# A change to a kernel

A Trainium2 kernel in raw Bass. Each change is traced through the code before it is run; then its result is given, and at the end why.

## The inputs

The reference program's inputs, by name, type and shape:

~~~text
x: float32 [8, 128, 256]
ctx_2048: float32 [8, 128, 256]
mask_BxS2_bk0: bool [8, 128]
g_xattn: float32 [2]
g_ffn: float32 [2]
L0_ffn_gate_w: float32 [256, 8]
L0_ffn_gate_b: float32 [8]
L0_ffn_w1: float32 [8, 256, 1024]
L0_ffn_b1: float32 [8, 1024]
L0_ffn_w2: float32 [8, 1024, 256]
L0_ffn_b2: float32 [8, 256]
L1_ffn_gate_w: float32 [64, 256]
L1_ffn_experts_w1: float32 [64, 176, 256]
L1_ffn_experts_w2: float32 [64, 256, 176]
L1_ffn_shared_gate_up: float32 [704, 256]
L1_ffn_shared_down: float32 [256, 352]
~~~

## The kernel

This version passes the check below. Parts that the changes do not touch are left out, as marked.

~~~python
import concourse.bass as bass
from concourse import mybir
from contextlib import ExitStack
F32 = mybir.dt.float32
F32R = mybir.dt.float32r
U8 = mybir.dt.uint8
ALU = mybir.AluOpType
ACT = mybir.ActivationFunctionType
AX_X = mybir.AxisListType.X
P = 128
B, S, D = 8, 128, 256
KD = D // P
TOK = B * S
HALF = TOK // 2
PAIRS = B // 2
E0, F0, TOP0 = 8, 1024, 2
E1, I1, TOP1, SH1 = 64, 176, 6, 352
EPS = 1e-5
NEG = -1e30
ROUNDS = 8
CH0 = F0 // P
EPR0 = E0 // ROUNDS
EPR1 = E1 // ROUNDS
# ... lines 24 to 29 stand in the diff
LAST = STEPS0 + STEPSH + STEPS1
WB_SH = CH0 * ROUNDS
WB1 = WB_SH + 2 * SHC
CREDIT = 2
def loads_before(layer, slot):
# ... lines 35 to 43 stand in the diff
        def sem(name):
            return stack.enter_context(nc.semaphore(name))
        xs = sb("xs", [P, B, D])
        xn = sb("xn", [P, B, D])
        xn_t = sb("xn_t", [P, KD, TOK])
        xt_hi = sb("xt_hi", [P, KD, TOK], F32R)
        xt_lo = sb("xt_lo", [P, KD, TOK], F32R)
        ctx_sb = sb("ctx_sb", [P, B, D])
        ctx_tsb = sb("ctx_tsb", [P, B, KD, S])
        mask_sb = sb("mask_sb", [P, B, S], U8)
# ... lines 54 to 60 left out
        row_inv = sb("row_inv", [P, B])
        row_gain = sb("row_gain", [P, B])
        stats = sb("stats", [P, B, 6])
        mean_var = sb("mean_var", [P, B, 2])
        std = sb("std", [P, B])
        rstd = sb("rstd", [P, B])
        gate_sb = [sb("gate0_sb", [P, KD, E0]), sb("gate1_sb", [P, KD, E1])]
        gate_b_sb = sb("gate_b_sb", [P, E0])
# ... lines 69 to 108 stand in the diff
        xn_turned, xn_t_ready, xt_hi_ready, xt_lo_ready = (sem(n) for n in ("xn_turned", "xn_t_ready", "xt_hi_ready", "xt_lo_ready"))
# ... lines 110 to 170 stand in the diff
            sp.wait_ge(stored, 16 * PAIRS)
        @block.gpsimd
        def _(pool):
            pool.memset(zero[:], 0.0).then_inc(const_ready, 1)
            pool.memset(ident[:], 0.0).then_inc(const_ready, 1)
            pool.wait_ge(const_ready, 2)
            pool.affine_select(out=ident[:], in_=ident[:], compare_op=ALU.not_equal, fill=1.0, base=0,
                               pattern=[[-1, P]], channel_multiplier=1).then_inc(const_ready, 1)
            pool.memset(scratch[:, 0:1], 0.0).then_inc(act_done, CREDIT)
            pool.memset(scratch[:, 1:2], 0.0).then_inc(mult_done, CREDIT)
            pool.memset(scratch[:, 2:3], 0.0).then_inc(down_done, CREDIT)
            pool.memset(scratch[:, 3:4], 0.0).then_inc(lo_done, CREDIT)
            def split(t, loads, block_no, free_after):
                pool.wait_ge(w_in[t], 16 * loads)
                if free_after is not None:
                    pool.wait_ge(down_done, free_after)
                pool.tensor_tensor(w_hi[:, t, :], stage[:, t, :], zero[:].broadcast_to([P, 2 * D]), ALU.add).then_inc(split_hi, 1)
                pool.wait_ge(split_hi, block_no + 1)
                pool.tensor_tensor(w_lo[:, t, :], stage[:, t, :], w_hi[:, t, :].bitcast(F32), ALU.subtract
# ... lines 190 to 203 stand in the diff
                    free = after_step(2 * ((ROUNDS - 1) * CH0 + t) + 1)
                else:
                    free = None
                split(t, loads_before(1, t) + 1, WB1 + t, free)
            with pool.Fori(1, ROUNDS) as i:
                for t in range(CH1):
                    split(t, i + (loads_before(1, t) + 1), i * CH1 + (WB1 + t),
                          (i - 1) * (2 * CH1) + after_step(BASE1 + 2 * t + 1))
        @block.tensor
        def _(pe):
            def turn_norm(n):
                for q in range(PAIRS):
                    for b in (2 * q, 2 * q + 1):
                        pe.wait_ge(xn_ready, (0, 1, 3)[n] * B + b + 1)
                        for k in range(KD):
                            m = nc.tensor.transpose(ps_t[q][:, k * 2 * S + (b % 2) * S:k * 2 * S + (b % 2 + 1) * S],
                                                    xn[:, b, k * P:(k + 1) * P], ident[:])
# ... lines 221 to 226 left out
            def up(dst, t, half, first_col):
                for k in range(KD):
                    m = three(dst, (w_hi, w_lo), lambda w: w[:, t, first_col + k * P:first_col + (k + 1) * P],
                              (xt_hi, xt_lo), lambda v: v[:, k, half * HALF:(half + 1) * HALF], k == 0, k == KD - 1)
                return m
            def down(t, half, start, stop):
                for d in range(KD):
                    m = three(ps_o[2 * d + half][:], (w_hi, w_lo), lambda w: w[:, t, D + d * P:D + (d + 1) * P],
                              (hid_hi, hid_lo), lambda v: v[:, half, :], start, stop)
                m.then_inc(down_done, 1)
            def up_step(half, t, step, block_no):
                if half == 0:
# ... lines 239 to 248 stand in the diff
                wbase = 0 if layer == 0 else WB1
                steps = 2 * chunks
                for s in range(steps):
                    ahead = s + 2
                    wrap = ahead >= steps
                    t, half = (ahead % steps) // 2, s % 2
                    if not (last and wrap):
# ... lines 256 to 290 stand in the diff
                pe.wait_ge(score1_ready, b + 1)
                for k in range(KD):
                    m = nc.tensor.matmul(ps_o[b // 2][:, (b % 2) * D:(b % 2 + 1) * D], ctx_tsb[:, b, k, :],
                                         score1[:, b % 2, k * D:(k + 1) * D], start=(k == 0), stop=(k == KD - 1))
                m.then_inc(read1_ready, 1)
            def turn_output(layer):
                pe.wait_ge(y_ready_act, 2 * (layer + 1))
                pe.wait_ge(y_ready_dve, 2 * (layer + 1))
                for b in range(B):
                    for d in range(KD):
                        m = nc.tensor.transpose(ps_t[b // 2][:, (b % 2) * D + d * P:(b % 2) * D + (d + 1) * P],
                                                y_t[:, d, b * S:(b + 1) * S], ident[:])
# ... lines 303 to 306 left out
            pe.wait_ge(ctx_t_in, 16)
            for b in range(B):
                pe.wait_ge(xn_t_ready, b // 2 + 1)
                for k in range(KD):
                    m = nc.tensor.matmul(ps_o[b // 4][:, (b % 4) * S:(b % 4 + 1) * S], xn_t[:, k, b * S:(b + 1) * S],
# ... lines 312 to 314 left out
            for b in range(B):
                pe.wait_ge(probs_ready, b + 1)
                m = nc.tensor.transpose(ps_o[2 + b // 4][:, (b % 4) * S:(b % 4 + 1) * S], probs[:, b, :], ident[:])
                if b % 4 == 3:
                    m.then_inc(probs_turned, 1)
            pe.wait_ge(ctx_in, 16)
            for b in range(B):
                pe.wait_ge(probs_t_ready, b // 4 + 1)
# ... lines 323 to 337 stand in the diff
                pe.wait_ge(xn_ready, 2 * B + b + 1)
                if b >= 4:
                    pe.wait_ge(score1_ready, b - 3)
                for k in range(KD):
                    m = nc.tensor.matmul(ps_t[b % 4][:, k * D:(k + 1) * D], xn[:, b, k * P:(k + 1) * P],
                                         ctx_sb[:, b, :], start=True, stop=True)
                m.then_inc(score1_done, 1)
                if b >= 1:
# ... lines 346 to 394 stand in the diff
                    nc.scalar.activation(y_t[:, 0, half * HALF:(half + 1) * HALF], ps_o[half][:], ACT.Copy,
                                         scale=tanh_g[:, 2 + layer:3 + layer]).then_inc(y_ready_act, 1)
            act.dma_start(mask_sb[:], mask.partition_broadcast(P)).then_inc(small_in, 16)
            act.dma_start(gains[:, 0:2], g_xattn.partition_broadcast(P)).then_inc(small_in, 16)
            act.dma_start(gains[:, 2:4], g_ffn.partition_broadcast(P)).then_inc(small_in, 16)
            root(0)
            act.wait_ge(small_in, 16 * 8)
            nc.scalar.activation(tanh_g[:], gains[:], ACT.Tanh).then_inc(gains_ready, 1)
            take_turned(0)
            for b in range(B):
                act.wait_ge(max_ready, b // 4 + 1)
                nc.scalar.activation(probs[:, b, :], masked[:, b, :], ACT.Exp, bias=neg_max[:, b:b + 1],
                                     scale=float(D) ** -0.5, accum_out=row_sum[:, b:b + 1]).then_inc(probs_ready, 1)
            for g in range(2):
                act.wait_ge(probs_turned, g + 1)
                nc.scalar.activation(probs_t[:, 4 * g:4 * g + 4, :].rearrange("p b s -> p (b s)"), ps_o[2 + g][:],
# ... lines 411 to 420 stand in the diff
                for s in range(2 * CH0):
                    step(s % 2, i * (2 * CH0) + s, ACT.Gelu_apprx_tanh, b1_round[:, s // 2:s // 2 + 1])
            outputs(0)
            root(2)
            for b in range(B):
                act.wait_ge(score1_done, b + 1)
                if b >= 2:
                    act.wait_ge(read1_ready, b - 1)
                nc.scalar.activation(score1[:, b % 2, :], ps_t[b % 4][:], ACT.Sigmoid, scale=float(S) ** -0.5
# ... lines 430 to 438 stand in the diff
            outputs(1)
        @block.vector
        def _(dve):
            count = [0]
            def link(ins):
                count[0] += 1
# ... lines 445 to 480 stand in the diff
                else:
# ... lines 482 to 524 stand in the diff
                    nc.vector.tensor_scalar(y_t[:, 1, half * HALF:(half + 1) * HALF], ps_o[2 + half][:],
                                            tanh_g[:, 2 + layer:3 + layer], None, ALU.mult).then_inc(y_ready_dve, 1)
                for q in range(PAIRS):
                    dve.wait_ge(y_turned, PAIRS * layer + q + 1)
                    pair = xs[:, 2 * q:2 * q + 2, :].rearrange("p b d -> p (b d)")
                    m = nc.vector.tensor_tensor(pair, ps_t[q][:], pair, ALU.add)
                    m.then_inc(out_ready, 1)
                dve.wait_ge(out_ready, PAIRS * (layer + 1))
            nc.vector.memset(masked, NEG)
            nc.vector.memset(pext[0][:], -1.0)
# ... lines 535 to 544 stand in the diff
                dve.wait_ge(score0_ready, g + 1)
                part = masked[:, 4 * g:4 * g + 4, :]
                link(nc.vector.copy_predicated(part, mask_sb[:, 4 * g:4 * g + 4, :],
                                               ps_o[g][:].rearrange("p (b s) -> p b s", b=4)))
                link(nc.vector.tensor_reduce(row_max[:, 4 * g:4 * g + 4], part, AX_X, ALU.max))
                nc.vector.tensor_scalar(neg_max[:, 4 * g:4 * g + 4], row_max[:, 4 * g:4 * g + 4], -float(D) ** -0.5, None,
                                        ALU.mult).then_inc(max_ready, 1)
            dve.wait_ge(probs_ready, B)
            link(nc.vector.reciprocal(row_inv[:], row_sum[:]))
            dve.wait_ge(gains_ready, 1)
            link(nc.vector.scalar_tensor_tensor(row_gain[:], row_inv[:], tanh_g[:, 0:1], valid_u8[:], ALU.mult, ALU.mult))
            for b in range(B):
                dve.wait_ge(read0_ready, 2 * (b // 2) + 2)
                m = nc.vector.scalar_tensor_tensor(xs[:, b, :], ps_t[b // 2][:, (b % 2) * D:(b % 2 + 1) * D],
# ... lines 559 to 570 stand in the diff
                dve.wait_ge(read1_ready, 2 * (b // 2) + 2)
                m = nc.vector.scalar_tensor_tensor(xs[:, b, :], ps_o[b // 2][:, (b % 2) * D:(b % 2 + 1) * D],
# ... lines 573 to 586 stand in the diff
    import concourse.bacc as bacc
    from concourse.bass_utils import run_bass_kernel_spmd
    a = {k: np.ascontiguousarray(v) for k, v in inputs.items()}
    def up_layout(rows):
        return rows.reshape(-1, P, KD, P).transpose(0, 3, 2, 1).reshape(-1, P, D)
    def padded(rows):
# ... lines 593 to 600 stand in the diff
        "ctx_t": a["ctx_2048"].reshape(B, S, KD, P).transpose(3, 0, 2, 1),
        "mask": a["mask_BxS2_bk0"],
        "g_xattn": a["g_xattn"],
        "g_ffn": a["g_ffn"],
        "gate0": a["L0_ffn_gate_w"].reshape(KD, P, E0).transpose(1, 0, 2),
        "gate0_b": a["L0_ffn_gate_b"],
        "w0": np.concatenate([up_layout(a["L0_ffn_w1"].transpose(0, 2, 1).reshape(E0 * F0, D)),
                              a["L0_ffn_w2"].reshape(-1, P, D)], axis=2),
        "b1": a["L0_ffn_b1"].reshape(-1, P).T,
        "b2": a["L0_ffn_b2"],
        "gate1": a["L1_ffn_gate_w"].reshape(E1, KD, P).transpose(2, 1, 0),
        "w1": np.concatenate([up_layout(a["L1_ffn_experts_w1"].reshape(E1 * I1, D)),
# ... lines 613 to 619 stand in the diff
    for name, v in arrays.items():
        arrays[name] = v = np.ascontiguousarray(v)
        args[name] = nc.dram_tensor(f"in_{name}", v.shape, mybir.dt.from_np(v.dtype), kind="ExternalInput").ap()
    out = nc.dram_tensor("out_x", (B, S, D), F32, kind="ExternalOutput").ap()
    flamingo_kernel(nc, **args, out=out)
    r = run_bass_kernel_spmd(nc, [{f"in_{k}": v for k, v in arrays.items()}], core_ids=[0])
    return r.results[0]["out_x"]
~~~

## The check

Each version is built for the chip and then run in the instruction-level simulator with its race detector on. The run must end, and the outputs must be finite and agree with the reference within bounds. A version can fail by a data race, a semaphore race, a deadlock, NaN or inf, wrong values, a read of memory that it has not written, or a refusal by the build. The simulator fills memory that was never written with NaN and refuses most reads of bytes that still belong to an earlier tile.

## Change 1, to the kernel above

~~~diff
--- before.py
+++ after.py
@@ -24,6 +24,9 @@
 CH1 = EPR1 * I1 // P
 SHC = -(-SH1 // P)
 SLOTS = CH1
+CSLOTS = 4
+SPAN0 = CH0 // 2
+COMB_AT = 3
 STEPS0, STEPSH, STEPS1 = 2 * CH0 * ROUNDS, 2 * SHC, 2 * CH1 * ROUNDS
 BASE_SH = STEPS0
 BASE1 = STEPS0 + STEPSH
@@ -35,9 +38,19 @@
     if layer == 0:
         return 0
     return (ROUNDS if slot < CH0 else 0) + (1 if slot < 2 * SHC else 0)
+def pieces(t):
+    found, row = [], t * P
+    while row < (t + 1) * P:
+        expert = row // I1
+        end = min((expert + 1) * I1, (t + 1) * P)
+        found.append((expert, row - t * P, end - t * P))
+        row = end
+    return found
+def spread_loads(slot, chunks):
+    return sum(len(pieces(t)) for t in range(chunks) if t % CSLOTS == slot)
 def flamingo_kernel(nc, x, ctx, ctx_t, mask, g_xattn, g_ffn, gate0, gate0_b, w0, b1, b2,
-                    gate1, w1, w_shared, sel_rows, out):
-    comb_rows = nc.dram_tensor("comb_rows", (2, 2, E1, TOK), F32).ap()
+                    gate1, w1, w_shared, out):
+    comb_rows = nc.dram_tensor("comb_rows", (2, E1, TOK), F32).ap()
     with ExitStack() as stack:
         def sb(name, shape, dt=F32):
             return stack.enter_context(nc.sbuf_tensor(name, shape, dt))
@@ -69,40 +82,34 @@
         b1_sb = sb("b1_sb", [P, WB_SH])
         b1_round = sb("b1_round", [P, CH0])
         b2_sb = sb("b2_sb", [E0, D])
-        sel_f = sb("sel_f", [2 * EPR1, CH1, P])
-        sel = sb("sel", [2 * EPR1, CH1, P], F32R)
-        ones_f = sb("ones_f", [2, P])
-        ones2 = sb("ones2", [2, P], F32R)
         stage = sb("stage", [P, SLOTS, 2 * D])
         w_hi = sb("w_hi", [P, SLOTS, 2 * D], F32R)
         w_lo = sb("w_lo", [P, SLOTS, 2 * D], F32R)
-        act_out = sb("act_out", [P, 2, HALF])
-        hid = sb("hid", [P, 2, HALF])
         hid_hi = sb("hid_hi", [P, 2, HALF], F32R)
         hid_lo = sb("hid_lo", [P, 2, HALF], F32R)
         y_t = sb("y_t", [P, KD, TOK])
         masked = y_t[:, 0, :].rearrange("p (b s) -> p b s", b=B)
         probs = y_t[:, 1, :].rearrange("p (b s) -> p b s", b=B)
-        probs_t = hid[:].rearrange("p h (b s) -> p (h b) s", s=S)
-        score1 = act_out
+        shared_act = y_t[:, 0, :].rearrange("p (h t) -> p h t", h=2)
+        shared_hid = y_t[:, 1, :].rearrange("p (h t) -> p h t", h=2)
+        probs_t = sb("probs_t", [P, B, S])
+        score1 = sb("score1", [P, 2, 2 * D])
         logit = sb("logit", [P, B * E1])
         expo = sb("expo", [P, B * E1])
         pext = [sb("pext0", [P, B, E0 + 8 - TOP0]), sb("pext1", [P, B, E1 + 8 - TOP1])]
         prep = [sb("prep0", [P, B, E0 + 8 - TOP0]), sb("prep1", [P, B, E1 + 8 - TOP1])]
         top8 = sb("top8", [P, B, 8])
         comb = sb("comb", [P, B, E1])
-        comb_t = sb("comb_t", [E0, TOK])
-        comb_hi = sb("comb_hi", [E1, TOK], F32R)
-        comb_lo = sb("comb_lo", [E1, TOK], F32R)
-        comb_next = sb("comb_next", [2 * EPR1, TOK])
-        comb_cur = sb("comb_cur", [2 * EPR1, TOK], F32R)
+        comb_t = sb("comb_t", [E1, TOK])
+        comb_b = sb("comb_b", [P, CSLOTS, TOK])
         zero = sb("zero", [P, 1])
         scratch = sb("scratch", [P, 4])
         ps_h = [stack.enter_context(nc.psum_tensor(f"ps_h{i}", [P, HALF], F32)) for i in range(2)]
-        ps_c = [stack.enter_context(nc.psum_tensor(f"ps_c{i}", [P, HALF], F32)) for i in range(2)]
+        ps_a = [stack.enter_context(nc.psum_tensor(f"ps_a{i}", [P, HALF], F32)) for i in range(2)]
         ps_o = [stack.enter_context(nc.psum_tensor(f"ps_o{i}", [P, HALF], F32)) for i in range(4)]
-        ps_t = ps_h + ps_c
-        x_in, ctx_in, ctx_t_in, small_in, sel_in = (sem(n) for n in ("x_in", "ctx_in", "ctx_t_in", "small_in", "sel_in"))
+        ps_t = ps_h + ps_a
+        x_in = [sem(f"x_in{q}") for q in range(PAIRS)]
+        ctx_in, ctx_t_in, small_in = (sem(n) for n in ("ctx_in", "ctx_t_in", "small_in"))
         const_ready = sem("const_ready")
         vec = sem("vec")
         gains_ready, var_ready, std_ready, xn_ready = (sem(n) for n in ("gains_ready", "var_ready", "std_ready", "xn_ready"))
@@ -110,61 +117,82 @@
         score0_ready, max_ready, probs_ready, probs_turned, probs_t_ready, read0_ready = (
             sem(n) for n in ("score0_ready", "max_ready", "probs_ready", "probs_turned", "probs_t_ready", "read0_ready"))
         score1_done, score1_ready, read1_ready, read1_used = (sem(n) for n in ("score1_done", "score1_ready", "read1_ready", "read1_used"))
-        logits_done, shifted_ready, expo_ready, comb_ready, comb_turned, comb_t_ready, comb_split, comb_out = (
-            sem(n) for n in ("logits_done", "shifted_ready", "expo_ready", "comb_ready", "comb_turned", "comb_t_ready", "comb_split", "comb_out"))
+        logits_done, shifted_ready, expo_ready, comb_ready, comb_turned, comb_t_ready, comb_out = (
+            sem(n) for n in ("logits_done", "shifted_ready", "expo_ready", "comb_ready", "comb_turned", "comb_t_ready", "comb_out"))
         w_in = [sem(f"w_in{t}") for t in range(SLOTS)]
-        w_split, comb_in, comb_copied = sem("w_split"), sem("comb_in"), sem("comb_copied")
-        up_done, sel_done, act_done, mult_done, hi_done, lo_done, down_done = (
-            sem(n) for n in ("up_done", "sel_done", "act_done", "mult_done", "hi_done", "lo_done", "down_done"))
+        w_split = sem("w_split")
+        comb_in = [sem(f"comb_in{c}") for c in range(CSLOTS)]
+        up_done, linear_done, act_done, mult_done, hi_done, lo_done, down_done = (
+            sem(n) for n in ("up_done", "linear_done", "act_done", "mult_done", "hi_done", "lo_done", "down_done"))
         y_ready_act, y_ready_dve, y_turned, out_ready, stored = (
             sem(n) for n in ("y_ready_act", "y_ready_dve", "y_turned", "out_ready", "stored"))
         split_hi, bias_ready = sem("split_hi"), sem("bias_ready")
         block = stack.enter_context(nc.Block())
         @block.sync
         def _(sp):
-            for q in range(4):
-                sp.dma_start(xs[:, 2 * q:2 * q + 2, :], x[2 * q:2 * q + 2].rearrange("b s d -> s b d")).then_inc(x_in, 16)
+            for q in range(PAIRS):
+                sp.dma_start(xs[:, 2 * q:2 * q + 2, :], x[2 * q:2 * q + 2].rearrange("b s d -> s b d")).then_inc(x_in[q], 16)
             sp.dma_start(ctx_tsb[:], ctx_t).then_inc(ctx_t_in, 16)
             sp.dma_start(ctx_sb[:], ctx.rearrange("b s d -> s b d")).then_inc(ctx_in, 16)
             for dst, src in ((gate_sb[0][:], gate0), (gate_sb[1][:], gate1), (gate_b_sb[:], gate0_b.partition_broadcast(P)),
                              (b1_sb[:], b1), (b2_sb[:], b2)):
                 sp.dma_start(dst, src).then_inc(small_in, 16)
-            sp.dma_start(sel_f[:], sel_rows).then_inc(sel_in, 16)
-            def load_weights(source, layer, i, t, block_no):
-                if block_no is not None:
-                    sp.wait_ge(w_split, block_no + 1)
-                sp.dma_start(stage[:, t, :], source[i, t]).then_inc(w_in[t], 16)
-            def load_comb(layer, n, source_round, epr):
-                if n is not None:
-                    sp.wait_ge(comb_copied, n)
-                for half in range(2):
-                    sp.dma_start(comb_next[half * epr:(half + 1) * epr, :],
-                                 comb_rows[layer, half].rearrange("(r e) t -> r e t", e=epr)[source_round]
-                                 ).then_inc(comb_in, 16)
+            def load_weights(block, t, split_no):
+                if split_no is not None:
+                    sp.wait_ge(w_split, split_no)
+                sp.dma_start(stage[:, t, :], block).then_inc(w_in[t], 16)
+            def spread0(i, part, steps_done):
+                if steps_done is not None:
+                    sp.wait_ge(mult_done, steps_done)
+                sp.dma_start(comb_b[:, part, :], comb_rows[0, i].partition_broadcast(P)).then_inc(comb_in[part], 16)
+            def spread1(i, t, steps_done):
+                if steps_done is not None:
+                    sp.wait_ge(mult_done, steps_done)
+                for expert, first, end in pieces(t):
+                    sp.dma_start(comb_b[first:end, t % CSLOTS, :],
+                                 comb_rows1[i, expert].partition_broadcast(end - first)).then_inc(comb_in[t % CSLOTS], 16)
+            def round0(i, first, last):
+                for t in range(CH0):
+                    if t % SPAN0 == 0:
+                        spread0(i, t // SPAN0, None if first else
+                                (i - 1) * (2 * CH0) + (2 * (t + SPAN0) + CREDIT))
+                    if not last:
+                        load_weights(w0_v[i + 1, t], t, i * CH0 + (t + 1))
+                    elif t < 2 * SHC:
+                        load_weights(w_shared[t], t, i * CH0 + (t + 1))
+                    else:
+                        load_weights(w1_v[0, t], t, i * CH0 + (t + 1))
+            def round1(i, first, last):
+                for t in range(CH1):
+                    if t >= CSLOTS:
+                        free = i * (2 * CH1) + (BASE1 + 2 * (t - CSLOTS + 1) + CREDIT)
+                    elif first:
+                        free = STEPS0 + CREDIT
+                    else:
+                        before = max(u for u in range(CH1) if u % CSLOTS == t)
+                        free = (i - 1) * (2 * CH1) + (BASE1 + 2 * (before + 1) + CREDIT)
+                    spread1(i, t, free)
+                    if not last:
+                        load_weights(w1_v[i + 1, t], t, i * CH1 + (WB1 + t + 1))
             w0_v = w0.rearrange("(i t) p n -> i t p n", t=CH0)
             w1_v = w1.rearrange("(i t) p n -> i t p n", t=CH1)
+            comb_rows1 = comb_rows[1].rearrange("(i e) t -> i e t", e=EPR1)
             for t in range(CH0):
-                load_weights(w0_v, 0, 0, t, None)
+                load_weights(w0_v[0, t], t, None)
+            for t in range(CH0, CH1):
+                load_weights(w1_v[0, t], t, None)
+            sp.wait_ge(comb_out, 16)
+            round0(0, True, False)
+            with sp.Fori(1, ROUNDS - 1) as i:
+                round0(i, False, False)
+            round0(ROUNDS - 1, False, True)
+            for t in range(2 * SHC):
+                load_weights(w1_v[0, t], t, WB_SH + t + 1)
             sp.wait_ge(comb_out, 32)
-            load_comb(0, None, 0, EPR0)
-            with sp.Fori(1, ROUNDS) as i:
-                for t in range(CH0):
-                    load_weights(w0_v, 0, i, t, (i - 1) * CH0 + t)
-                    if t == 0:
-                        load_comb(0, i, i, EPR0)
-            for j in range(2 * SHC):
-                sp.wait_ge(w_split, (ROUNDS - 1) * CH0 + j + 1)
-                sp.dma_start(stage[:, j, :], w_shared[j]).then_inc(w_in[j], 16)
-            for t in list(range(2 * SHC, CH1)) + list(range(2 * SHC)):
-                before = WB_SH + t if t < 2 * SHC else ((ROUNDS - 1) * CH0 + t if t < CH0 else None)
-                load_weights(w1_v, 1, 0, t, before)
-            sp.wait_ge(comb_out, 64)
-            load_comb(1, ROUNDS, 0, EPR1)
-            with sp.Fori(1, ROUNDS) as i:
-                for t in range(CH1):
-                    load_weights(w1_v, 1, i, t, (i - 1) * CH1 + t + WB1)
-                    if t == 0:
-                        load_comb(1, i + ROUNDS, i, EPR1)
+            round1(0, True, False)
+            with sp.Fori(1, ROUNDS - 1) as i:
+                round1(i, False, False)
+            round1(ROUNDS - 1, False, True)
             for q in range(PAIRS):
                 sp.wait_ge(out_ready, PAIRS + q + 1)
                 sp.dma_start(out[2 * q:2 * q + 2].rearrange("b s d -> s b d"), xs[:, 2 * q:2 * q + 2, :]).then_inc(stored, 16)
@@ -190,14 +218,22 @@
                                    ).then_inc(w_split, 1)
             def after_step(step):
                 return step + 1 + CREDIT
+            def lower_half(n):
+                for q in range(PAIRS):
+                    pool.wait_ge(xt_hi_ready, PAIRS * n + q + 1)
+                    cols = slice(q * 2 * S, (q + 1) * 2 * S)
+                    pool.tensor_tensor(xt_lo[:, :, cols], xn_t[:, :, cols], xt_hi[:, :, cols].bitcast(F32),
+                                       ALU.subtract).then_inc(xt_lo_ready, 1)
             for t in range(CH0):
                 split(t, 1, t, None)
+            lower_half(0)
             with pool.Fori(1, ROUNDS) as i:
                 for t in range(CH0):
                     split(t, i + 1, i * CH0 + t, (i - 1) * (2 * CH0) + after_step(2 * t + 1))
             for j in range(2 * SHC):
                 split(j, ROUNDS + 1, WB_SH + j, after_step(2 * ((ROUNDS - 1) * CH0 + j) + 1))
-            for n, t in enumerate(range(CH1)):
+            lower_half(1)
+            for t in range(CH1):
                 if t < 2 * SHC:
                     free = after_step(BASE_SH + 2 * (t % SHC) + 1)
                 elif t < CH0:
@@ -239,10 +275,6 @@
                     pe.wait_ge(w_split, block_no + 1)
                 pe.wait_ge(act_done, step + 1)
                 up(ps_h[half][:], t, half, 0).then_inc(up_done, 1)
-            def select(half, lhs, rounds_copied, rows):
-                pe.wait_ge(comb_copied, rounds_copied)
-                nc.tensor.matmul(ps_c[half][:], lhs, comb_cur[0:rows, half * HALF:(half + 1) * HALF],
-                                 start=True, stop=True).then_inc(sel_done, 1)
             def round_steps(layer, i, last):
                 chunks = CH0 if layer == 0 else CH1
                 base = 0 if layer == 0 else BASE1
@@ -256,35 +288,24 @@
                         up_step(half, t, i * steps + (base + ahead), i * chunks + (wbase + ahead // 2))
                     pe.wait_ge(lo_done, i * steps + (base + s + 1 + CREDIT))
                     down(s // 2, half, False, last and s >= steps - 2)
-                    if last and wrap:
-                        continue
-                    if layer == 1:
-                        select(half, sel[:, t, :], i + (ROUNDS + 1 + (1 if wrap else 0)), 2 * EPR1)
-                    elif t == 0:
-                        select(half, ones2[:], i + 2, 2 * EPR0)
             def rounds(layer):
-                base, wbase = (0, 0) if layer == 0 else (BASE1, WB1)
-                for half in range(2):
-                    up_step(half, 0, base + half, wbase)
-                    if layer == 0:
-                        select(half, ones2[:], 1, 2 * EPR0)
-                    else:
-                        select(half, sel[:, 0, :], ROUNDS + 1, 2 * EPR1)
                 with pe.Fori(0, ROUNDS - 1) as i:
                     round_steps(layer, i, False)
                 round_steps(layer, ROUNDS - 1, True)
-            def router(layer):
+            def logits(layer, bank):
                 experts = (E0, E1)[layer]
                 for b in range(B):
                     pe.wait_ge(xn_t_ready, PAIRS * (layer + 1) + b // 2 + 1)
                     for k in range(KD):
-                        m = nc.tensor.matmul(ps_o[0][:, b * experts:(b + 1) * experts],
+                        m = nc.tensor.matmul(bank[:, b * experts:(b + 1) * experts],
                                              xn_t[:, k, b * S:(b + 1) * S], gate_sb[layer][:, k, :],
                                              start=(k == 0), stop=(k == KD - 1))
                 m.then_inc(logits_done, 1)
+            def turn_comb(layer, banks):
+                experts = (E0, E1)[layer]
                 pe.wait_ge(comb_ready, layer + 1)
                 for b in range(B):
-                    m = nc.tensor.transpose(ps_o[1 + b // 4][0:experts, (b % 4) * S:(b % 4 + 1) * S],
+                    m = nc.tensor.transpose(banks[b // 4][0:experts, (b % 4) * S:(b % 4 + 1) * S],
                                             comb[:, b, 0:experts], ident[:])
                 m.then_inc(comb_turned, 1)
             def read1(b):
@@ -323,15 +344,16 @@
                 nc.tensor.matmul(ps_t[b // 2][:, (b % 2) * D:(b % 2 + 1) * D], probs_t[:, b, :], ctx_sb[:, b, :],
                                  start=True, stop=True).then_inc(read0_ready, 1)
             turn_norm(1)
-            router(0)
+            logits(0, ps_o[0])
+            for half in range(2):
+                pe.wait_ge(xt_lo_ready, 2 * half + 2)
+                up_step(half, 0, half, 0)
+            turn_comb(0, ps_o[1:3])
             pe.wait_ge(comb_t_ready, 2)
-            pe.wait_ge(comb_split, 1)
             for d in range(KD):
                 for half in range(2):
                     nc.tensor.matmul(ps_o[2 * d + half][:], b2_sb[:, d * P:(d + 1) * P],
-                                     comb_t[:, half * HALF:(half + 1) * HALF], start=True, stop=False)
-            pe.wait_ge(xt_hi_ready, PAIRS)
-            pe.wait_ge(xt_lo_ready, PAIRS)
+                                     comb_t[0:E0, half * HALF:(half + 1) * HALF], start=True, stop=False)
             rounds(0)
             turn_output(0)
             for b in range(B):
@@ -346,49 +368,74 @@
                     read1(b - 1)
             read1(B - 1)
             turn_norm(2)
-            router(1)
-            pe.wait_ge(comb_split, 2)
-            pe.wait_ge(xt_hi_ready, 2 * PAIRS)
-            pe.wait_ge(xt_lo_ready, 2 * PAIRS)
-            for s in range(STEPSH + 2):
-                if s < STEPSH:
-                    up_step(s % 2, s // 2, BASE_SH + s, WB_SH + SHC + s // 2)
-                if s >= 2:
-                    pe.wait_ge(lo_done, BASE_SH + s - 1 + CREDIT)
-                    down((s - 2) // 2, s % 2, s < 4, False)
-                if s < STEPSH:
-                    up(ps_c[s % 2][:], SHC + s // 2, s % 2, 0).then_inc(sel_done, 1)
+            pe.wait_ge(xn_t_ready, 3 * PAIRS)
+            logits(1, ps_a[0])
+            for s in range(STEPSH):
+                if s < 2:
+                    pe.wait_ge(xt_lo_ready, PAIRS + 2 * s + 2)
+                if s % 2 == 0:
+                    pe.wait_ge(w_split, WB_SH + s // 2 + 1)
+                pe.wait_ge(act_done, BASE_SH + s + CREDIT)
+                up(ps_h[0][:], s // 2, s % 2, 0).then_inc(up_done, 1)
+                if s % 2 == 0:
+                    pe.wait_ge(w_split, WB_SH + SHC + s // 2 + 1)
+                pe.wait_ge(mult_done, BASE_SH + s + CREDIT)
+                up(ps_h[1][:], SHC + s // 2, s % 2, 0).then_inc(linear_done, 1)
+                if s >= 1:
+                    pe.wait_ge(lo_done, BASE_SH + s + CREDIT)
+                    down((s - 1) // 2, (s - 1) % 2, s < 3, False)
+                if s == COMB_AT:
+                    turn_comb(1, ps_a)
+            pe.wait_ge(act_done, BASE1 + CREDIT)
+            up_step(0, 0, BASE1, WB1)
+            pe.wait_ge(mult_done, BASE1 + CREDIT)
+            up_step(1, 0, BASE1 + 1, WB1)
+            pe.wait_ge(lo_done, BASE1 + CREDIT)
+            down(SHC - 1, 1, False, False)
             rounds(1)
             turn_output(1)
         @block.scalar
         def _(act):
             def root(n):
-                act.wait_ge(var_ready, n + 1)
-                nc.scalar.activation(std[:], mean_var[:, :, 1], ACT.Sqrt).then_inc(std_ready, 1)
+                for g in range(2):
+                    act.wait_ge(var_ready, 2 * n + g + 1)
+                    nc.scalar.activation(std[:, 4 * g:4 * g + 4], mean_var[:, 4 * g:4 * g + 4, 1], ACT.Sqrt
+                                         ).then_inc(std_ready, 1)
             def take_turned(n):
                 for q in range(PAIRS):
                     act.wait_ge(xn_turned, PAIRS * n + q + 1)
                     nc.scalar.activation(xn_t[:, :, q * 2 * S:(q + 1) * 2 * S],
                                          ps_t[q][:].rearrange("p (k t) -> p k t", k=KD), ACT.Copy).then_inc(xn_t_ready, 1)
-                    if n > 0:
-                        act.wait_ge(xn_t_ready, PAIRS * n + q + 1)
-                        nc.scalar.activation(xt_hi[:, :, q * 2 * S:(q + 1) * 2 * S],
-                                             xn_t[:, :, q * 2 * S:(q + 1) * 2 * S], ACT.Copy).then_inc(xt_hi_ready, 1)
-            def router(layer):
+                for q in range(PAIRS if n > 0 else 0):
+                    act.wait_ge(xn_t_ready, PAIRS * n + q + 1)
+                    nc.scalar.activation(xt_hi[:, :, q * 2 * S:(q + 1) * 2 * S],
+                                         xn_t[:, :, q * 2 * S:(q + 1) * 2 * S], ACT.Copy).then_inc(xt_hi_ready, 1)
+            def exponent(layer):
                 act.wait_ge(shifted_ready, layer + 1)
                 n = B * (E0, E1)[layer]
                 nc.scalar.activation(expo[:, 0:n], logit[:, 0:n], ACT.Exp).then_inc(expo_ready, 1)
-                act.wait_ge(comb_split, layer + 1)
-                for half, rows in enumerate((comb_hi, comb_lo)):
-                    act.dma_start(comb_rows[layer, half, 0:(E0, E1)[layer], :], rows[0:(E0, E1)[layer], :].bitcast(F32)
-                                  ).then_inc(comb_out, 16)
+            def take_comb(layer, banks):
+                experts = (E0, E1)[layer]
+                act.wait_ge(comb_turned, layer + 1)
+                for g in range(2):
+                    nc.scalar.activation(comb_t[0:experts, g * HALF:(g + 1) * HALF], banks[g][0:experts, :], ACT.Copy
+                                         ).then_inc(comb_t_ready, 1)
+                act.wait_ge(comb_t_ready, 2 * (layer + 1))
+                act.dma_start(comb_rows[layer, 0:experts, :], comb_t[0:experts, :]).then_inc(comb_out, 16)
+            def upper_half(half, step_no, hidden):
+                act.wait_ge(mult_done, step_no + 1 + CREDIT)
+                act.wait_ge(down_done, step_no + 1)
+                nc.scalar.activation(hid_hi[:, half, :], hidden, ACT.Copy).then_inc(hi_done, 1)
             def step(half, step_no, func, bias):
                 act.wait_ge(up_done, step_no + 1)
-                act.wait_ge(mult_done, step_no + 1)
-                nc.scalar.activation(act_out[:, half, :], ps_h[half][:], func, bias=bias).then_inc(act_done, 1)
-                act.wait_ge(mult_done, step_no + 1 + CREDIT)
-                act.wait_ge(down_done, step_no + 1)
-                nc.scalar.activation(hid_hi[:, half, :], hid[:, half, :], ACT.Copy).then_inc(hi_done, 1)
+                act.wait_ge(lo_done, step_no + 1)
+                nc.scalar.activation(ps_a[half][:], ps_h[half][:], func, bias=bias).then_inc(act_done, 1)
+                upper_half(half, step_no, ps_a[half][:])
+            def shared_step(half, step_no):
+                act.wait_ge(up_done, step_no + 1)
+                act.wait_ge(lo_done, step_no + 1)
+                nc.scalar.activation(shared_act[:, half, :], ps_h[0][:], ACT.Silu).then_inc(act_done, 1)
+                upper_half(half, step_no, shared_hid[:, half, :])
             def outputs(layer):
                 for half in range(2):
                     act.wait_ge(down_done, (STEPS0, LAST)[layer] + CREDIT)
@@ -411,10 +458,9 @@
                                      ACT.Copy).then_inc(probs_t_ready, 1)
             root(1)
             take_turned(1)
-            router(0)
-            for g in range(2):
-                nc.scalar.activation(comb_t[:, g * HALF:(g + 1) * HALF], ps_o[1 + g][0:E0, :], ACT.Copy
-                                     ).then_inc(comb_t_ready, 1)
+            exponent(0)
+            take_comb(0, ps_o[1:3])
+            nc.scalar.preload_act_table(ACT.Gelu_apprx_tanh)
             with act.Fori(0, ROUNDS) as i:
                 nc.scalar.activation(b1_round[:], b1_sb[:, bass.ds(i * CH0, CH0)], ACT.Copy).then_inc(bias_ready, 1)
                 act.wait_ge(bias_ready, i + 1)
@@ -430,9 +476,11 @@
                                      ).then_inc(score1_ready, 1)
             root(3)
             take_turned(2)
-            router(1)
+            exponent(1)
             for s in range(STEPSH):
-                step(s % 2, BASE_SH + s, ACT.Silu, 0.0)
+                shared_step(s % 2, BASE_SH + s)
+                if s == COMB_AT:
+                    take_comb(1, ps_a)
             with act.Fori(0, ROUNDS) as i:
                 for s in range(2 * CH1):
                     step(s % 2, i * (2 * CH1) + (BASE1 + s), ACT.Silu, 0.0)
@@ -445,36 +493,33 @@
                 ins.then_inc(vec, 1)
                 dve.wait_ge(vec, count[0])
             def layernorm(n):
-                for b in range(B):
-                    if n == 0 and b % 2 == 0:
-                        dve.wait_ge(x_in, 16 * PAIRS)
-                    m = nc.vector.bn_stats(stats[:, b, :], xs[:, b, :])
-                link(m)
-                for b in range(B):
-                    m = nc.vector.bn_aggr(mean_var[:, b, :], stats[:, b, :])
-                link(m)
-                nc.vector.tensor_scalar(mean_var[:, :, 1], mean_var[:, :, 1], EPS, None, ALU.add).then_inc(var_ready, 1)
-                dve.wait_ge(std_ready, n + 1)
-                link(nc.vector.reciprocal(rstd[:], std[:]))
-                for b in range(B):
-                    nc.vector.tensor_scalar(xn[:, b, :], xs[:, b, :], mean_var[:, b, 0:1], rstd[:, b:b + 1],
-                                            ALU.subtract, ALU.mult).then_inc(xn_ready, 1)
+                for g in range(2):
+                    part = slice(4 * g, 4 * g + 4)
+                    for b in range(4 * g, 4 * g + 4):
+                        if n == 0 and b % 2 == 0:
+                            dve.wait_ge(x_in[b // 2], 16)
+                        m = nc.vector.bn_stats(stats[:, b, :], xs[:, b, :])
+                    link(m)
+                    for b in range(4 * g, 4 * g + 4):
+                        m = nc.vector.bn_aggr(mean_var[:, b, :], stats[:, b, :])
+                    link(m)
+                    nc.vector.tensor_scalar(mean_var[:, part, 1], mean_var[:, part, 1], EPS, None, ALU.add
+                                            ).then_inc(var_ready, 1)
+                for g in range(2):
+                    part = slice(4 * g, 4 * g + 4)
+                    dve.wait_ge(std_ready, 2 * n + g + 1)
+                    link(nc.vector.reciprocal(rstd[:, part], std[:, part]))
+                    for b in range(4 * g, 4 * g + 4):
+                        nc.vector.tensor_scalar(xn[:, b, :], xs[:, b, :], mean_var[:, b, 0:1], rstd[:, b:b + 1],
+                                                ALU.subtract, ALU.mult).then_inc(xn_ready, 1)
                 dve.wait_ge(xn_ready, B * (n + 1))
-            def lower_half(n):
-                for q in range(PAIRS):
-                    dve.wait_ge(xt_hi_ready, PAIRS * n + q + 1)
-                    cols = slice(q * 2 * S, (q + 1) * 2 * S)
-                    nc.vector.tensor_tensor(xt_lo[:, :, cols], xn_t[:, :, cols], xt_hi[:, :, cols].bitcast(F32),
-                                            ALU.subtract).then_inc(xt_lo_ready, 1)
-                dve.wait_ge(xt_lo_ready, PAIRS * (n + 1))
             def over(v, n):
                 return v.unsqueeze(2).broadcast_to([P, B, n])
-            def router(layer):
-                experts, top = ((E0, TOP0), (E1, TOP1))[layer]
-                lg = logit[:, 0:B * experts].rearrange("p (b e) -> p b e", b=B)
-                ex = expo[:, 0:B * experts].rearrange("p (b e) -> p b e", b=B)
-                raw = ps_o[0][:, 0:B * experts].rearrange("p (b e) -> p b e", b=B)
-                pe_, pr = pext[layer], prep[layer]
+            def routed(v, layer):
+                return v[:, 0:B * (E0, E1)[layer]].rearrange("p (b e) -> p b e", b=B)
+            def shift(layer, bank):
+                experts = (E0, E1)[layer]
+                lg, raw = routed(logit, layer), routed(bank, layer)
                 dve.wait_ge(logits_done, layer + 1)
                 if layer == 0:
                     link(nc.vector.tensor_tensor(lg, raw, gate_b_sb[:].unsqueeze(1).broadcast_to([P, B, E0]), ALU.add))
@@ -482,43 +527,45 @@
                     link(nc.vector.tensor_copy(lg, raw))
                 link(nc.vector.tensor_reduce(row_max[:], lg, AX_X, ALU.max))
                 nc.vector.tensor_tensor(lg, lg, over(row_max[:], experts), ALU.subtract).then_inc(shifted_ready, 1)
+            def find_top(layer):
+                experts, top = ((E0, TOP0), (E1, TOP1))[layer]
+                ex, with_marks, without_top = routed(expo, layer), pext[layer], prep[layer]
                 dve.wait_ge(expo_ready, layer + 1)
                 link(nc.vector.tensor_reduce(row_sum[:], ex, AX_X, ALU.add))
                 link(nc.vector.reciprocal(row_inv[:], row_sum[:]))
-                link(nc.vector.tensor_tensor(pe_[:, :, 0:experts], ex, over(row_inv[:], experts), ALU.mult))
+                link(nc.vector.tensor_tensor(with_marks[:, :, 0:experts], ex, over(row_inv[:], experts), ALU.mult))
                 for b in range(B):
-                    m = nc.vector.max(top8[:, b, :], pe_[:, b, 0:experts])
+                    m = nc.vector.max(top8[:, b, :], with_marks[:, b, 0:experts])
                 link(m)
                 link(nc.vector.memset(top8[:, :, top:8], -1.0))
                 for b in range(B):
-                    m = nc.vector.match_replace(pr[:, b, :], top8[:, b, :], pe_[:, b, :], 0.0)
+                    m = nc.vector.match_replace(without_top[:, b, :], top8[:, b, :], with_marks[:, b, :], 0.0)
                 link(m)
+            def combine(layer):
+                experts, top = ((E0, TOP0), (E1, TOP1))[layer]
+                ex = routed(expo, layer)
                 link(nc.vector.tensor_reduce(row_sum[:], top8[:, :, 0:top], AX_X, ALU.add))
                 link(nc.vector.reciprocal(row_inv[:], row_sum[:]))
-                link(nc.vector.tensor_tensor(ex, pe_[:, :, 0:experts], pr[:, :, 0:experts], ALU.subtract))
+                link(nc.vector.tensor_tensor(ex, pext[layer][:, :, 0:experts], prep[layer][:, :, 0:experts], ALU.subtract))
                 nc.vector.tensor_tensor(comb[:, :, 0:experts], ex, over(row_inv[:], experts), ALU.mult
                                         ).then_inc(comb_ready, 1)
-                dve.wait_ge(comb_turned, layer + 1)
-                for g in range(2):
-                    cols = slice(g * HALF, (g + 1) * HALF)
-                    bank = ps_o[1 + g][0:experts, :]
-                    link(nc.vector.tensor_copy(comb_hi[0:experts, cols], bank))
-                    m = nc.vector.tensor_tensor(comb_lo[0:experts, cols], bank, comb_hi[0:experts, cols].bitcast(F32),
-                                                ALU.subtract)
-                m.then_inc(comb_split, 1)
-                dve.wait_ge(comb_split, layer + 1)
-            def copy_comb(n, rows):
-                dve.wait_ge(comb_in, n)
-                nc.vector.tensor_copy(comb_cur[0:rows, :], comb_next[0:rows, :]).then_inc(comb_copied, 1)
-            def step(half, step_no, sel_no):
+            def lower(half, step_no, hidden):
+                dve.wait_ge(hi_done, step_no + 1)
+                nc.vector.tensor_tensor(hid_lo[:, half, :], hidden, hid_hi[:, half, :].bitcast(F32),
+                                        ALU.subtract).then_inc(lo_done, 1)
+            def step(half, step_no, slot, loads):
                 dve.wait_ge(act_done, step_no + 1 + CREDIT)
-                if sel_no is not None:
-                    dve.wait_ge(sel_done, sel_no)
-                dve.wait_ge(lo_done, step_no + 1)
-                nc.vector.tensor_tensor(hid[:, half, :], ps_c[half][:], act_out[:, half, :], ALU.mult).then_inc(mult_done, 1)
-                dve.wait_ge(hi_done, step_no + 1)
-                nc.vector.tensor_tensor(hid_lo[:, half, :], hid[:, half, :], hid_hi[:, half, :].bitcast(F32),
-                                        ALU.subtract).then_inc(lo_done, 1)
+                if loads is not None:
+                    dve.wait_ge(comb_in[slot], loads)
+                nc.vector.tensor_tensor(ps_a[half][:], ps_a[half][:], comb_b[:, slot, half * HALF:(half + 1) * HALF],
+                                        ALU.mult).then_inc(mult_done, 1)
+                lower(half, step_no, ps_a[half][:])
+            def shared_step(half, step_no, linear_no):
+                dve.wait_ge(act_done, step_no + 1 + CREDIT)
+                dve.wait_ge(linear_done, linear_no + 1)
+                nc.vector.tensor_tensor(shared_hid[:, half, :], ps_h[1][:], shared_act[:, half, :], ALU.mult
+                                        ).then_inc(mult_done, 1)
+                lower(half, step_no, shared_hid[:, half, :])
             def outputs(layer):
                 for half in range(2):
                     dve.wait_ge(down_done, (STEPS0, LAST)[layer] + CREDIT)
@@ -535,10 +582,6 @@
             nc.vector.memset(pext[1][:], -1.0)
             link(nc.vector.memset(stats[:], 0.0))
             layernorm(0)
-            link(nc.vector.memset(ones_f[:], 1.0))
-            nc.vector.tensor_copy(ones2[:], ones_f[:])
-            dve.wait_ge(sel_in, 16)
-            link(nc.vector.tensor_copy(sel[:], sel_f[:]))
             dve.wait_ge(small_in, 16 * 8)
             link(nc.vector.tensor_reduce(valid_u8[:], mask_sb[:], AX_X, ALU.max))
             for g in range(2):
@@ -559,12 +602,13 @@
                                                    row_gain[:, b:b + 1], xs[:, b, :], ALU.mult, ALU.add)
             link(m)
             layernorm(1)
-            lower_half(0)
-            router(0)
+            shift(0, ps_o[0])
+            find_top(0)
+            combine(0)
             with dve.Fori(0, ROUNDS) as i:
-                copy_comb(i * 32 + 32, 2 * EPR0)
                 for s in range(2 * CH0):
-                    step(s % 2, i * (2 * CH0) + s, i * 2 + (s + 1) if s < 2 else None)
+                    chunk = s // 2
+                    step(s % 2, i * (2 * CH0) + s, chunk // SPAN0, i * 16 + 16 if s % (2 * SPAN0) == 0 else None)
             outputs(0)
             layernorm(2)
             for b in range(B):
@@ -573,14 +617,19 @@
                                                    tanh_g[:, 1:2], xs[:, b, :], ALU.mult, ALU.add)
             link(m)
             layernorm(3)
-            lower_half(1)
-            router(1)
-            for s in range(STEPSH):
-                step(s % 2, BASE_SH + s, 2 * ROUNDS + s + 1)
+            shift(1, ps_a[0])
+            find_top(1)
+            shared_step(0, BASE_SH, 0)
+            combine(1)
+            for s in range(1, STEPSH):
+                shared_step(s % 2, BASE_SH + s, s)
             with dve.Fori(0, ROUNDS) as i:
-                copy_comb(i * 32 + (ROUNDS + 1) * 32, 2 * EPR1)
                 for s in range(2 * CH1):
-                    step(s % 2, i * (2 * CH1) + (BASE1 + s), i * (2 * CH1) + (2 * ROUNDS + STEPSH + s + 1))
+                    chunk, slot = s // 2, s // 2 % CSLOTS
+                    layer0 = ROUNDS if slot < CH0 // SPAN0 else 0
+                    loads = (i * (16 * spread_loads(slot, CH1)) + 16 * (layer0 + spread_loads(slot, chunk + 1))
+                             if s % 2 == 0 else None)
+                    step(s % 2, i * (2 * CH1) + (BASE1 + s), slot, loads)
             outputs(1)
 def kernel(**inputs):
     import numpy as np
@@ -593,8 +642,6 @@
         return np.concatenate([rows, np.zeros((SHC * P - rows.shape[0], rows.shape[1]), rows.dtype)])
     gu = a["L1_ffn_shared_gate_up"]
     down = padded(a["L1_ffn_shared_down"].T).reshape(SHC, P, D)
-    sel_rows = np.zeros((2, EPR1, CH1 * P), np.float32)
-    sel_rows[:, np.arange(CH1 * P) // I1, np.arange(CH1 * P)] = 1.0
     arrays = {
         "x": a["x"],
         "ctx": a["ctx_2048"],
@@ -613,7 +660,6 @@
                               a["L1_ffn_experts_w2"].transpose(0, 2, 1).reshape(-1, P, D)], axis=2),
         "w_shared": np.concatenate([np.concatenate([up_layout(padded(gu[:SH1])), down], axis=2),
                                     np.concatenate([up_layout(padded(gu[SH1:])), np.zeros_like(down)], axis=2)]),
-        "sel_rows": sel_rows.reshape(2 * EPR1, CH1, P),
     }
     nc = bacc.Bacc("TRN2", target_bir_lowering=False, num_devices=1)
     args = {}
~~~

### Trace

1. The hunks in order.
 - Constants: CSLOTS=4, SPAN0=4, COMB_AT=3; new `pieces` and `spread_loads`; `comb_rows` becomes (2, E1, TOK).
 - Tensors: sel, ones, act_out, hid and the comb hi/lo/next/cur buffers go; probs_t, score1 and comb_b come; ps_c becomes ps_a; y_t gains the aliases shared_act and shared_hid.
 - Semaphores: x_in and comb_in become lists; linear_done comes.
 - SP: new weight and comb loops.
 - Pool: takes over `lower_half`.
 - PE: router split into `logits` and `turn_comb`, shared loop reordered, select matmuls removed.
 - ACT: `root` in two halves, activation output in ps_a, `take_comb`, a table preload.
 - DVE: layernorm in two halves, router split, multiply in ps_a by comb_b.
 - Host: sel_rows removed.

2. Constants: CH0=8, CH1=11, SHC=3, SLOTS=11, STEPS0=128, STEPSH=6, STEPS1=176, BASE_SH=128, BASE1=134, LAST=310, WB_SH=64, WB1=70. SBUF adds 4096+4096+16384=24576 bytes per partition and drops about 36 KiB, so it shrinks. PSUM is 2+2+4=8 banks, exactly full.

3. Operand legality. The multiply has `ps_a[half]` in and out plus `comb_b` in SBUF. `lower` has ps_a and hid_hi. The shared multiply has ps_h[1] and SBUF. The Trainium skill's PSUM page allows VectorE one PSUM tensor input and 4-byte writes; each instruction keeps to that. Pool's `lower_half` touches xt_lo, xn_t and xt_hi, all SBUF, so the ban on GpSimd in PSUM is not met.

4. Layernorm halves. var_ready and std_ready rise by 2 per n; the waits are `2 * n + g + 1`. Group 1's bn_aggr writes columns 4..7 while ACT may read columns 4..7 only after the second var_ready; disjoint for group 0. At the next n, bn_aggr follows the earlier std_ready waits, and `dve.wait_ge(xn_ready, B * (n + 1))` closes the reads of mean_var and rstd. x_in[b//2] reaches 16 for its own DMA only. Closed.

5. Who orders xt_hi and xt_lo for PE? The xt_hi waits are gone. Pool waits xt_hi_ready 1..4, then 5..8. PE waits xt_lo_ready 2 and 4, later 6 and 8, and half 0 uses pairs 0 and 1. ACT now copies all four xn_t pairs out of ps_t before any xt_hi, so xt_lo_ready>=2 also shows that ps_h is free for the early `up_step`. Pool reaches lower_half(0) after eight splits that need only initial loads, and reaches lower_half(1) after the shared splits, which need only the w_shared loads and layer 0 downs. No cycle.

6. Layer 0 steps in ps_a. act_done, mult_done, lo_done and down_done start at 2. Step s: ACT waits up_done>=s+1 and lo_done>=s+1, meaning step s-2 is finished in the same bank, then writes ps_a[s%2]. DVE waits act_done>=s+3 and multiplies; ACT waits mult_done>=s+3 and reads; DVE waits hi_done>=s+1 and subtracts. Meanwhile ACT step s+1 writes the other bank. Within a bank the two engines strictly alternate, so no collision. hid_hi waits down_done>=s+1, i.e. down s-2; hid_lo follows through hi_done.

7. Does mult_done lose its credit order, since ACT no longer waits `mult_done >= step_no + 1`? The first multiply follows an act that waited lo_done>=1, and that memset is queued behind the mult_done memset on Pool. Even as a sum, the first wait for 3 needs both the credit 2 and one DVE increment. Closed.

8. SP, layer 0. After comb_out>=16, round 0 fills comb_b slots 0 and 1. Round i part 0 waits (i-1)*16+10, eight multiplies of round i-1; part 1 waits (i-1)*16+18, all sixteen. DVE waits i*16+16 at s=0 and s=8. Weights: round 0 slot t waits w_split t+1; round 7 loads w_shared in slots 0..5 and w1 in 6 and 7. Slots 8..10 were loaded at the start. Counts at the w1 split are 8+1+1=10 for slots 0..5, 9 for 6 and 7, 1 for 8..10, matching `loads_before(1, t) + 1`. Round i-1 needs only weights loaded in round i-2, so the in-order queue does not block itself.

9. Layer 0 router banks. turn_comb uses ps_o[1] and ps_o[2]; ACT copies to comb_t, PE waits comb_t_ready 2 before the b2 matmuls overwrite ps_o. ps_o[0] was read by `shift` before comb_ready. The DMA out of comb_t waits `comb_t_ready` 2. The layer 1 overwrite of comb_t follows that DMA through comb_out, SP, comb_in, DVE and ACT.

10. Shared phase. logits(1, ps_a[0]) follows xn_t_ready>=12, so ACT has emptied all ps_t banks. Eight groups of 64 columns run one after another, so a later `start` clears no open sum. Step s: ps_h[0] waits act_done>=130+s, ps_h[1] waits mult_done>=130+s, both meaning step s-1 has been read. Step 5: 135 and 135. down(s-1) waits lo_done 130+s; the start flag is true for s=1 and 2, one for each half. shared_act[half] is rewritten only after lo_done shows s-2. shared_hid[half] is rewritten by DVE after its own `lower` at s-2, which waited ACT's hi_done. y_t was consumed by turn_output(0) before the second layer began.

11. Does turn_comb at s=3 deadlock? DVE issues shift, find_top, shared step 0, combine, then step 1. PE at s=1 needs of DVE's shared steps only step 0, its multiply and its `lower`; at s=3 comb_ready is 2 without further PE work. ACT takes comb after its own step 3, whose inputs PE issued before turn_comb. ps_a[0] was last read by `shift`, ps_a[1] by take_turned(2). ACT step 134 writes ps_a after its own copies. Closed.

12. Hand-over: act_done>=136 then up step 134; mult_done>=136 then up step 135 into ps_h[1]; lo_done>=136 then the last down. w_split 71 needs down_done 132, shared step 129, already issued at s=2. Split of slot 5 needs 136, which the last down supplies without any comb load. No cycle.

13. Layer 1 comb slots. `pieces(1)` is expert 0 in rows 0..48 and expert 1 in 48..128; 11*128=8*176, so no index overruns. Slots 0..3 initially wait mult_done 130. Chunk 4 waits 134+2+2=138, chunk 0's two multiplies. In later rounds `before` is 8, 9, 10, 7. Slot 0 holds chunks 0, 4, 8 with 1, 2, 2 pieces: in round 0 the waits are 16*(8+1)=144, 176, 208; round 7 adds 7*80=560, ending at 768. The DMA page warns that DMAs sharing a semaphore can fill each other's counts. Here the waits demand the full total of everything issued, and the next chunk in the slot waits for the multiply. Closed.

14. SP order in layer 1: before spread1(i,t) stands the weight load for t-1, waiting on split (i,t-1), which needs down (i-1,t-1), always earlier than chunk (i,t). A middle case, spread1(3,4), waits 3*22+138=204, chunk 0 of round 3, whose comb and weights are already queued. The last round loads no weights. No block.

15. Outputs write y_t after down_done 130 or 312, so the shared aliases are dead. probs_t and score1 keep their shapes as [P, B, S] and 512 columns per slot. `preload_act_table` and `partition_broadcast` on a register-indexed row are builder matters; the Trainium skill does not say, and no printed line shows a refusal.

16. No fault stands. The riskiest new access is the in-place multiply in ps_a shared by ACT and DVE; `act.wait_ge(lo_done, step_no + 1)` with the mult_done and hi_done waits closes it. The next is the multi-piece comb_b load, closed by the full count in `loads`. The remaining doubt is the builder's view of the new calls. The forecast is a pass.

Verdict before the run: it passes the check (chance of passing: 86 in 100).

### Result

The version passed the check.

## Why change 1 passed

A near version failed with a data race:

~~~text
PsumBankConflict: PSUM bank conflict (core 0): Activation READ(ps_a0) and the earlier PE WRITE(ps_a0) both use PSUM bank 2, partitions 0-31, and nothing orders them: the earlier instruction is PE instruction #1700 and engine Activation is only synchronized with PE instructions through #1688.
Prior Instruction I-1628 :  PE Matmult out=[dt.float32@ps_a0_set+192:[[512, 128], [1, 64]]] in=[dt.float32@gate1_sb_set+64:[[128, 128], [1, 64]], dt.float32@xn_t_set+1408:[[2048, 128], [1, 128]]] start_tensor_calc=False stop_tensor_calc=True tile_size=(128, 128) tile_position=(0, 0) 
[cut]
~~~

From that version to this one:

~~~diff
--- before.py
+++ after.py
@@ -369,4 +369,5 @@
             read1(B - 1)
             turn_norm(2)
+            pe.wait_ge(xn_t_ready, 3 * PAIRS)
             logits(1, ps_a[0])
             for s in range(STEPSH):
~~~

The delicate place is `logits(1, ps_a[0])`. Since `ps_t = ps_h + ps_a`, `ps_a[0]` is also `ps_t[2]`, the bank that holds pair 2 of the transposes from `turn_norm(2)`. ACT empties the four banks in order in `take_turned(2)`, raising `xn_t_ready` to 9, 10, 11 and 12.

Inside `logits` the wait for tokens `b` is `PAIRS * (layer + 1) + b // 2 + 1`. For b = 0 to 3 that is 9 or 10, which says nothing about pair 2. The line `pe.wait_ge(xn_t_ready, 3 * PAIRS)` asks for 12 first, so every ACT read of the old transposes is over before the first logit is written.

The near version lacks only that line. Its message names ACT's read of `ps_a0` and an earlier PE write with output offset 192 and width 64: b = 3, k = 1, a matmul that waited only for 10. ACT's read of pair 2 waits for `xn_turned`, and the message says that ACT is synchronized with PE only through #1688, while the write is #1700.

The deciding rule is the message's bank conflict; the Trainium skill's PSUM page gives the same rule per bank and 32-partition quadrant. The kernel before the change wrote its logits to `ps_o[0]`, which is not among the `ps_t` banks.

On a chip. No chip run of this version is shown, and a pass in the simulator leaves that open.

The trace in hindsight. The forecast was right. Step 10 decided it: "follows xn_t_ready>=12, so ACT has emptied all ps_t banks". That is the line the near version lacks, although step 16 ranked the in-place multiply in `ps_a` as riskier. Step 15 left `preload_act_table` and the register-indexed `partition_broadcast` open; the pass settles that the build accepts both. Lines left out did not carry the verdict.

To carry over. When a result is moved into a PSUM bank that an alias list also uses for earlier transposes, check that the writer's first wait covers the last read of that very bank, and not only the operands of its first matmul.
